# A change to a kernel

A Trainium2 kernel in raw Bass. Each change is traced through the code before it is run; then its result is given, and at the end why.

## The inputs

From the reference program:

~~~python
kernel_name = 'mk_conv_preact_d2_conv_nhwc192_r2_d35baf'
~~~

The reference program's inputs, by name, type and shape:

~~~text
x: float32 [2, 128, 128, 96]
L0_conv_w_qkv: float32 [1, 1, 96, 288]
L0_conv_b_qkv: float32 [288]
L0_conv_w_dw: float32 [3, 3, 1, 288]
L0_conv_b_dw: float32 [288]
L0_conv_temperature: float32 [1, 4, 1, 1]
L0_conv_w_out: float32 [1, 1, 96, 96]
L0_conv_b_out: float32 [96]
~~~

## The kernel

This version passes the check below. Parts that the changes do not touch are left out, as marked.

~~~python
from contextlib import ExitStack
import concourse.bass as bass
from concourse import mybir
ALU = mybir.AluOpType
ACT = mybir.ActivationFunctionType
X = mybir.AxisListType.X
F32 = mybir.dt.float32
F16 = mybir.dt.float16
BF16 = mybir.dt.bfloat16
I32 = mybir.dt.int32
U32 = mybir.dt.uint32
P = 128
B, H, W, C = 2, 128, 128, 96
# ... lines 14 to 16 left out
GN = 32
# ... lines 18 to 21 left out
MG = 16
MC = 8
KK = 9
MR = MC * KK
HM, WM = W - 2, C - 2
ROUND = 1.5 * 2.0 ** 23
BIG = 1.0e30
TWO_ONES = 0x3C003C00
PADW = W + 2
XCR = C + 6
QROWS = 32
# ... lines 33 to 38 stand in the diff
    def done(self, ins):
        self.n += 1
        ins.then_inc(self.sem, 1)
        return self.n
    def then_wait(self, ins):
        self.eng.wait_ge(self.sem, self.done(ins))
def chunk_stats(nc, img, row, stats, q, groups):
    for g in groups:
        last = nc.vector.bn_stats(stats[:, g, bass.ds(q, 1), :].rearrange("p a s -> p (a s)"),
                                  img[:, bass.ds(row, QROWS), GC * g:GC * g + GC])
    return last
def group_stats_local(nc, c, stats, part, dev):
    parts = stats[:].rearrange("p g q (e s) -> p g (q e) s", s=3)
    m, v = parts[:, :, :, 1], parts[:, :, :, 2]
    c.then_wait(nc.vector.tensor_reduce(part[:, 0, :], m, X, ALU.add))
    nc.vector.tensor_reduce(part[:, 1, :], v, X, ALU.add)
    c.then_wait(nc.vector.tensor_scalar(part[:, 0, :], part[:, 0, :], 0.5 / NQ, None, ALU.mult))
    c.then_wait(nc.vector.tensor_tensor(dev[:], m, part[:, 0, :].unsqueeze(2).to_broadcast([P, GN, 2 * NQ]),
                                        ALU.subtract))
    c.then_wait(nc.vector.tensor_tensor(dev[:], dev[:], dev[:], ALU.mult))
    c.then_wait(nc.vector.tensor_reduce(part[:, 2, :], dev[:], X, ALU.add))
    c.then_wait(nc.vector.scalar_tensor_tensor(part[:, 1, :], part[:, 2, :], float(QROWS * GC // 2),
                                               part[:, 1, :], ALU.mult, ALU.add))
    c.then_wait(nc.vector.tensor_scalar(part[:, 1, :], part[:, 1, :], 1.0 / (H * GC), None, ALU.mult))
def group_stats(nc, dve, c, stats, dev, part, ps, mom, ready, summed, rooted):
# ... lines 64 to 68 left out
    c.then_wait(nc.vector.tensor_tensor(part[:, 0, :], part[:, 0, :], mom[:, 0, :], ALU.subtract))
    c.then_wait(nc.vector.tensor_tensor(part[:, 0, :], part[:, 0, :], part[:, 0, :], ALU.mult))
    c.then_wait(nc.vector.tensor_tensor(part[:, 1, :], part[:, 1, :], part[:, 0, :], ALU.add))
# ... lines 72 to 74 left out
def group_stats_sums(nc, pe, k, part, ps, ready, summed):
    for step, line in ((0, 3), (1, 1)):
        pe.wait_ge(ready, step + 1)
        nc.tensor.matmul(ps[:, step, :], k["mean_ones"][:, :], part[:, line, :], start=True,
# ... lines 79 to 83 left out
def stack_weights(eng, hi, lo, wa, wb, wc, sem, sem_c):
    def move(dst, src, sem):
        eng.dma_start(dst, src).then_inc(sem, 16)
# ... lines 87 to 91 left out
    for dx in range(3):
        move(wc[32 * dx:32 * dx + 32], by_dx(hi, slice(64, C), dx), sem_c)
        move(wc[C + dx:C + dx + 1], by_dx(hi, slice(C, CV), dx), sem_c)
        move(wc[C + 3 + dx:C + 4 + dx], by_dx(lo, slice(C, CV), dx), sem_c)
def prepare(nc, k, ins, x, img):
    with ExitStack() as ctx:
        sb = lambda n, s, d: ctx.enter_context(nc.sbuf_tensor(n, s, d))
        sem = lambda n: ctx.enter_context(nc.semaphore(n))
        w_aug = sb("w_aug", [CV, 3 * C], F32)
        dw_all = sb("dw_all", [CV, KK, 3 * C], F32)
        b_dw = sb("b_dw_row", [CV, 3 * C], F32)
        w_full = sb("w_full", [CV, KK, 3 * C], F32)
        wqk_hi = sb("wqk_hi", [CV, KK, 2 * C], F16)
        wqk_lo = sb("wqk_lo", [CV, KK, 2 * C], F16)
# ... lines 106 to 115 left out
        def _(sp):
# ... lines 117 to 119 left out
            sp.dma_start(dw_all[0:C].rearrange("p t o -> p (t o)"), w_dw.to_broadcast([C, KK * 3 * C])
# ... lines 121 to 125 left out
            for h in range(HEADS):
                sp.dma_start(k["temp"][HC * h:HC * h + HC, :],
                             ins["temperature"].rearrange("a h b c -> (a b c) h")[:, h:h + 1]
                             .to_broadcast([HC, 1])).then_inc(weights_in, 16)
# ... lines 130 to 137 left out
        def _(pool):
            nc.gpsimd.memset(k["ident"][:, :], 0.0)
            nc.gpsimd.memset(k["same_head"][:, :], 0.0)
            nc.gpsimd.memset(k["order3"][:], 0.0)
            nc.gpsimd.memset(k["same_block"][:, :], 1.0)
# ... lines 143 to 148 left out
            nc.gpsimd.iota(plane_i[:, :], [[0, 1]], base=0, channel_multiplier=1)
            nc.gpsimd.iota(iota_i[:, :], [[1, 32]], base=0, channel_multiplier=0).then_inc(zeroed, 1)
            pool.wait_ge(zeroed, 1)
            nc.gpsimd.affine_select(k["ident"][:, :], k["ident"][:, :], [[-1, P]], ALU.not_equal, 1.0,
                                    base=0, channel_multiplier=1)
            for j in range(3):
                nc.gpsimd.affine_select(k["order3"][:, j, :], k["order3"][:, j, :], [[-1, MC], [-MC, 3], [-3 * MC, 3]],
                                        ALU.not_equal, 1.0, base=-3 * MC * j, channel_multiplier=1)
            nc.gpsimd.affine_select(k["same_head"][:, :], k["same_head"][:, :], [[-HC, HEADS], [0, HC]],
                                    ALU.is_ge, -BIG, base=0, channel_multiplier=1)
            nc.gpsimd.affine_select(k["same_block"][:, :], k["same_block"][:, :], [[-MC, KK], [0, MC]],
                                    ALU.is_ge, 0.0, base=0, channel_multiplier=1)
            nc.gpsimd.affine_select(k["group_planes"][:, :], k["group_planes"][:, :], [[1, P]],
                                    ALU.is_ge, 0.0, base=0, channel_multiplier=-MC).then_inc(zeroed, 1)
            pool.wait_ge(zeroed, 2)
            nc.gpsimd.affine_select(k["group_planes"][:, :], k["group_planes"][:, :], [[-1, P]],
                                    ALU.is_ge, 0.0, base=MC - 1, channel_multiplier=MC)
            nc.gpsimd.affine_select(k["same_head"][:, :], k["same_head"][:, :], [[HC, HEADS], [0, HC]],
                                    ALU.is_ge, -BIG, base=HC - 1, channel_multiplier=-1)
            nc.gpsimd.affine_select(k["same_block"][:, :], k["same_block"][:, :], [[MC, KK], [0, MC]],
                                    ALU.is_ge, 0.0, base=MC - 1, channel_multiplier=-1).then_inc(pooled, 1)
        @block.vector
        def _(dve):
            c = Count(dve, dve_own)
            dve.wait_ge(pooled, 1)
            nc.vector.tensor_scalar(k["minus_ident"][:, :], k["ident"][:, :], -1.0, None, ALU.mult)
            nc.vector.tensor_copy(k["ident16"][:, :], k["ident"][:, :])
            nc.vector.tensor_copy(k["iota"][:, :], iota_i[:, :])
            nc.vector.tensor_copy(k["group_base"][:, :], plane_i[:, :])
            nc.vector.tensor_reduce(k["own"][:, :], k["ident"][0:MR, 0:MR].rearrange("p (j d) -> p d j", d=MC), X,
                                    ALU.add)
            c.then_wait(nc.vector.tensor_scalar(plane_i[:, :], plane_i[:, :], MC - 1, None, ALU.bitwise_and))
            plane_f = k["plane_f"]
            c.then_wait(nc.vector.tensor_copy(plane_f[:, :], plane_i[:, :]))
            nc.vector.tensor_scalar(k["group_base"][:, :], k["group_base"][:, :], plane_f[:, :], float(PLANE),
                                    ALU.subtract, ALU.mult)
            for half_ in range(2):
# ... lines 186 to 195 stand in the diff
                                                .unsqueeze(1).to_broadcast([CV, 3, 3, 3 * C]), ALU.mult))
            c.then_wait(nc.vector.tensor_tensor(w_full[C:CV, 4, :], w_full[C:CV, 4, :], b_dw[C:CV, :], ALU.add))
            dve.sem_inc(made, 1)
            dve.wait_ge(rounded, 1)
            nc.vector.scalar_tensor_tensor(wqk_lo[:], w_full[:, :, 0:2 * C], WSCALE, wqk_hi[:], ALU.mult,
                                           ALU.subtract).then_inc(split, 1)
# ... lines 202 to 209 left out
        def _(act):
            act.wait_ge(made, 1)
            nc.scalar.activation(wqk_hi[:], w_full[:, :, 0:2 * C], ACT.Copy, scale=WSCALE).then_inc(rounded, 1)
        @block.tensor
        def _(pe):
            pe.wait_ge(pooled, 1)
            pe.wait_ge(made, 1)
            for t in range(KK):
                last = nc.tensor.transpose(ps_wv[:, t // 5, (t % 5) * CV:(t % 5) * CV + CV],
                                           w_full[:, t, 2 * C:3 * C], k["ident"][0:CV, 0:CV])
            last.then_inc(turned, 1)
ATT_SEMS = ("stat_ready", "stat_summed", "stat_rooted", "a_dve", "padded", "ones_made", "ones_in", "turned",
            "normed", "hi_done", "lo_done", "mom_row", "mom_col", "conv_done", "qk_lo", "gram_done",
            "gram_out", "att", "att_pe", "att_act", "wf_split", "wf_in", "outs", "evac",
            "sq_made", "sq_added", "ones_below", "wfc_in") \
    + ("rows_ready0", "rows_ready1", "parts_in0", "parts_in1")
def attention(nc, b, k, x, img, x1_dram, x1_out, sems):
    UNITS = H // 4
    PAIRS = H // 2
    TOP = 12
    MOVES = 6
    with ExitStack() as ctx:
        sb = lambda n, s, d: ctx.enter_context(nc.sbuf_tensor(f"{n}{b}", s, d))
        psum = lambda n, s: ctx.enter_context(nc.psum_tensor(f"{n}{b}", s, F32))
        xa = sb("xa", [P, H + 2, PADW], F16)
        xb = sb("xb", [P, H + 2, PADW], F16)
        xc = sb("xc", [XCR, H + 2, PADW], F16)
# ... lines 237 to 245 left out
        gram = sb("gram", [C, 3 * C], F32)
# ... lines 247 to 250 left out
        wf = sb("wf", [CV, KK, C], F32)
        wf_hi = sb("wf_hi", [CV, KK, C], F16)
        wf_lo = sb("wf_lo", [CV, KK, C], F16)
        wfa, wfb = sb("wfa", [P, KK, C], F16), sb("wfb", [P, KK, C], F16)
        wfc = sb("wfc", [XCR, 3, C], F16)
        ps = [psum(f"ps_a{j}_", [P, 512]) for j in range(2)]
# ... lines 257 to 259 left out
        (stat_ready, stat_summed, stat_rooted, dve_own, padded, ones_made, ones_in, turned, normed, hi_done, lo_done,
         mom_row, mom_col, conv_done, qk_lo, gram_done, gram_out, att, att_pe, att_act, wf_split, wf_in,
         outs, evac, sq_made, sq_added,
         ones_below, wfc_in) = (
            sems[n] for n in ATT_SEMS[:28])
        rows_ready = [sems[f"rows_ready{j}"] for j in range(2)]
        parts_in = [sems[f"parts_in{j}"] for j in range(2)]
# ... lines 267 to 269 left out
        def _(sp):
# ... lines 271 to 300 left out
            shift_ones(TOP * PADW - 2, (H + 2) * PADW - 2, ones_below)
# ... lines 302 to 309 left out
            for q in range(NQ):
                sp.wait_ge(evac, (q + 1) * (QROWS // 4))
                rows = slice(QROWS * q, QROWS * q + QROWS)
# ... lines 313 to 315 left out
        def _(pool):
            nc.gpsimd.memset(low[:].rearrange("p s y x -> p (s y x)").bitcast(U32), 0).then_inc(ones_made, 1)
            pool.wait_ge(ones_made, 1)
            def ones(first, end, made):
# ... lines 320 to 322 left out
                border = xc[C:CV, 0, :] if first == 0 else xc[C:CV, H + 1, :]
                nc.gpsimd.memset(border, 0.0)
                rows = slice(max(first, 1), min(end, H + 1))
# ... lines 326 to 330 left out
            for t, n in ((xa, P), (xb, P), (xc, C)):
                for row in (0, H + 1):
                    last = nc.gpsimd.memset(t[0:n, row, :], 0.0)
            for col in (0, W + 1):
                last = nc.gpsimd.memset(xa[0:C, 1:H + 1, col:col + 1], 0.0)
            nc.gpsimd.memset(sq_sum[:, :], 0.0).then_inc(padded, 1)
            pool.wait_ge(padded, 1)
            ones(TOP, H + 2, 3)
            def add_squares(u, s, first=False):
# ... lines 340 to 342 left out
                nc.gpsimd.tensor_tensor(sq_sum[:, :], sq_sum[:, :], squares[:, s, :], ALU.add
# ... lines 344 to 351 left out
        def _(dve):
            c = Count(dve, dve_own)
            group_stats(nc, dve, c, k["stats"], k["dev"], part, ps_s, mom, stat_ready, stat_summed, stat_rooted)
            c.then_wait(nc.vector.tensor_copy(mom_c[0:1].rearrange("p m (g j) -> p m g j", j=GC),
                                              mom[0:1].unsqueeze(3).to_broadcast([1, 2, GN, GC])))
# ... lines 357 to 360 left out
            def norm(u, s, first=False):
# ... lines 362 to 365 left out
                nc.vector.tensor_scalar(z[:, s, :], ps_w[0:C, s, :], mom_t[:, 0:1], mom_t[:, 1:2], ALU.subtract,
                                        ALU.mult).then_inc(normed, 1)
# ... lines 368 to 374 left out
            def qk_low(u, s):
                dve.wait_ge(sq_made, u + 1)
                nc.vector.tensor_tensor(qk[:, s, :, 2 * C:4 * C],
                                        ps[s][:, 0:4 * C].rearrange("p (r o) -> p r o", r=2),
                                        qk[:, s, :, 0:2 * C], ALU.subtract).then_inc(qk_lo, 1)
# ... lines 380 to 391 left out
            dve.wait_ge(gram_out, 1)
            g = lambda j: gram[:, j * C:j * C + C]
            c.then_wait(nc.vector.tensor_tensor(sc[:, :], g(0), g(1), ALU.add))
            c.then_wait(nc.vector.tensor_tensor(sc[:, :], sc[:, :], g(2), ALU.add))
# ... lines 396 to 399 left out
            c.then_wait(nc.vector.tensor_tensor(small[:, 6:7], small[:, 5:6], k["temp"][:, :], ALU.mult))
# ... lines 401 to 404 left out
            c.then_wait(nc.vector.tensor_reduce(small[:, 7:8], sc[:, :], X, ALU.max))
            c.then_wait(nc.vector.tensor_scalar(small[:, 8:9], small[:, 7:8], -1.0, None, ALU.mult))
# ... lines 407 to 409 left out
            c.then_wait(nc.vector.tensor_scalar(probs[:, :], probs[:, :], small[:, 10:11], None, ALU.mult))
            dve.sem_inc(att, 1)
            dve.wait_ge(att_act, 4)
            c.then_wait(nc.vector.tensor_tensor(wf[C:CV, 4, :], wf[C:CV, 4, :], k["b_out"][C:CV, :], ALU.add))
            dve.sem_inc(att, 1)
            dve.wait_ge(att_act, 5)
            nc.vector.scalar_tensor_tensor(wf_lo[:], wf[:], WSCALE, wf_hi[:], ALU.mult, ALU.subtract
                                           ).then_inc(wf_split, 1)
            def add_rows(u, s):
                dve.wait_ge(outs, u + 1)
                rows = img[:, bass.ds(u * 4, 4), :]
                nc.vector.scalar_tensor_tensor(rows, ps[s][:, 0:4 * C].rearrange("p (y c) -> p y c", c=C),
                                               1.0 / WSCALE, rows, ALU.mult, ALU.add).then_inc(evac, 1)
            PER = QROWS // 4
            for j in range(PER):
                add_rows(j, j % 2)
            with dve.Fori(1, NQ) as q:
                dve.wait_ge(evac, q * PER)
                for j in range(PER):
                    add_rows(q * PER + j, j % 2)
                    chunk_stats(nc, img, q * QROWS - QROWS, k["stats"], q - 1,
                                range(GN // PER * j, GN // PER * (j + 1)))
            dve.wait_ge(evac, UNITS)
            c.then_wait(chunk_stats(nc, img, H - QROWS, k["stats"], NQ - 1, range(GN)))
        @block.scalar
        def _(act):
            group_stats_root(nc, act, k, ps_s, mom, stat_summed, stat_rooted)
            def high(u, s):
                act.wait_ge(normed, u + 1)
                nc.scalar.activation(xa[0:C, bass.ds(u * 4 + 1, 4), 1:W + 1],
                                     z[:, s, :].rearrange("p (y x) -> p y x", x=W), ACT.Copy).then_inc(hi_done, 1)
            def qk_high(u, s, first=False):
# ... lines 442 to 444 left out
                nc.scalar.activation(qk[:, s, :, 0:2 * C], ps[s][:, 0:4 * C].rearrange("p (r o) -> p r o", r=2),
                                     ACT.Copy)
# ... lines 447 to 463 left out
            nc.scalar.activation(gram[:, :], ps_g[0][0:C, 0:3 * C], ACT.Copy).then_inc(gram_out, 1)
            act.wait_ge(gram_done, PAIRS + 2)
            nc.scalar.activation(small[:, 2:4], ps_g[1][0:C, 0:2], ACT.Sqrt, scale=float(P)).then_inc(att_act, 1)
# ... lines 467 to 470 left out
            nc.scalar.activation(mix[:, :], ps[1][0:C, 0:C], ACT.Copy).then_inc(att_act, 1)
            act.wait_ge(att_pe, 3)
            nc.scalar.activation(wf[:, 0:5, :], ps_w[0:CV, 0, 0:5 * C].rearrange("p (t o) -> p t o", o=C), ACT.Copy)
            nc.scalar.activation(wf[:, 5:9, :], ps_w[0:CV, 1, 0:4 * C].rearrange("p (t o) -> p t o", o=C),
                                 ACT.Copy).then_inc(att_act, 1)
            act.wait_ge(att, 4)
            nc.scalar.activation(wf_hi[:], wf[:], ACT.Copy, scale=WSCALE).then_inc(att_act, 1)
        @block.tensor
        def _(pe):
            def turn(u, s, first=False):
# ... lines 481 to 484 left out
                for r in range(4):
                    last = nc.tensor.transpose(ps_w[0:C, s, r * W:r * W + W], img[:, 4 * u + r, :], k["ident"][:, :])
                last.then_inc(turned, 1)
            def conv(bank, y, rows, wa, wb, wc, n, sem_):
                for r in range(rows):
                    out = bank[:, r * n:r * n + n]
                    for t, (dy, dx) in enumerate(TAPS):
# ... lines 492 to 517 left out
            for j in range(2):
                last = nc.tensor.matmul(ps[0][0:C, j:j + 1], mom_c[0:1, j, :], k["ident"][0:1, 0:1], start=True,
# ... lines 520 to 561 left out
            nc.tensor.transpose(ps[0][0:C, 0:C], sc[:, :], k["ident"][0:C, 0:C]).then_inc(att_pe, 1)
# ... lines 563 to 566 left out
            for t in range(KK):
# ... lines 568 to 579 left out
            for r in range(4):
                for t, (dy, dx) in enumerate(TAPS):
# ... lines 582 to 586 left out
                    mm(r, xc[:, r + dy, 0:W], wfc[:, dy, :])
            nc.tensor.matmul(ps[0][:, 0:4 * C], k["zeros"][:, 0:P], k["zeros"][:, 0:4 * C], start=False, stop=True,
                             skip_group_check=True).then_inc(outs, 1)
            conv_out(1, 1, True)
            for u in range(2, UNITS):
                conv_out(u, u % 2)
GRAM_SEMS = ("m_ready", "m_summed", "m_rooted", "m_dve", "m_cleared", "m_normed", "m_hi", "m_lo", "turned_h", "turned_l",
             "out_h", "out_l", "chunk_done", "f_out", "grams_out", "post_pe", "post_act", "picks", "picks_spread",
             "pick_pe")
def motif_grams(nc, b, k, img, f_dram, x1_out, att_sems, sems):
    CHUNK = 24
    COLS = CHUNK + 2
    PIECE = 12
    PIECES = C // PIECE
    UNITS = C // 2
    PER_PIECE = PIECE // 2
    PER_CHUNK = CHUNK // 2
    BLOCKS = 31
    XP = W + 2
    TCOLS = MG * COLS * CK
    LAG = 2
    with ExitStack() as ctx:
        sb = lambda n, s, d: ctx.enter_context(nc.sbuf_tensor(f"{n}{b}", s, d))
# ... lines 610 to 612 left out
        part = sb("m_part", [P, 4, GN], F32)
        mom = sb("m_mom", [P, 2, GN], F32)
        g_half = sb("g_half", [CW, MG, CW], F32)
        g_turn = sb("g_turn", [MR, MG, MR], F32)
        g_all = sb("g_all", [MR, MG, MR], F32)
# ... lines 618 to 624 stand in the diff
        sel = sb("sel", [MG, 6, KK], F32)
        block_picks = sb("block_picks", [MG, 3, KK], F32)
        both = sb("both", [P, 2, 3, KK], F32)
        bank = [ctx.enter_context(nc.psum_tensor(f"ps_m{j}_{b}", [P, 512], F32)) for j in range(8)]
        acc, ps_hi, ps_lo = bank[0:4], bank[4:6], bank[6:8]
        ps_s, ps_t, ps_a = bank[7], bank[4:7], bank[0:2]
        (ready, summed, rooted, own, cleared, normed, hi_done, lo_done, turn_hi, turn_lo, out_hi, out_lo, chunk_done,
         f_out, gram_out, post_pe, post_act, picks, picks_spread, pick_pe) = (sems[n] for n in GRAM_SEMS)
        PER = 6
        sums = lambda: ps_s[:, 0:2 * GN].rearrange("p (a g) -> p a g", g=GN)
        piece = lambda j: img[:, :, PIECE * j:PIECE * j + PIECE]
        half = lambda j, h: split[j % 2][:, h, 0:W, :]
        six = lambda t: t[:].bitcast(F16)[0:HM, 0:6 * P].rearrange("p (j g c) -> p j g c", g=MG, c=MC)
        def columns(t, col):
            v = t[0:HM, 0:TCOLS].rearrange("p (g j c) -> p j g c", g=MG, c=MC)
            return v[:, 3 * col:3 * col + 6]
        def places(u):
            q = min(u // PER_CHUNK, C // CHUNK - 1)
            at = [(q, 2 * u - CHUNK * q)]
            return ([(q - 1, CHUNK)] if u == PER_CHUNK * q and q > 0 else []) + at
        block = ctx.enter_context(nc.Block())
        @block.sync
        def _(sp):
# ... lines 648 to 651 left out
            for q in range(NQ):
                rows = slice(QROWS * q, QROWS * q + QROWS)
                sp.dma_start(f_dram[:, QROWS * C * q:QROWS * C * (q + 1)],
                             img[:, rows, :].rearrange("p a c -> p (a c)")).then_inc(f_out, 16)
            sp.wait_ge(f_out, 16 * NQ)
        @block.gpsimd
        def _(pool):
# ... lines 659 to 662 left out
            for j in range(PIECES):
                pool.wait_ge(hi_done, j + 1)
                nc.gpsimd.tensor_tensor(half(j, 1), piece(j), half(j, 0), ALU.subtract).then_inc(lo_done, 1)
        @block.scalar
        def _(act):
            group_stats_root(nc, act, k, sums(), mom, summed, rooted)
            def high(j):
# ... lines 670 to 672 left out
                nc.scalar.activation(half(j, 0), piece(j), ACT.Copy).then_inc(hi_done, 1)
            def out(u):
                act.wait_ge(turn_hi, u + 1)
                for q, col in places(u):
                    if q < 2:
                        act.wait_ge(cleared, q + 1)
                    else:
                        act.wait_ge(chunk_done, q - 1)
                    last = nc.scalar.activation(columns(turned_hi[q % 2], col), six(ps_hi[u % 2]), ACT.Copy)
                last.then_inc(out_hi, 1)
            high(0)
            high(1)
            for u in range(UNITS):
# ... lines 686 to 703 stand in the diff
            for j in range(4):
                nc.tensor.matmul(acc[j][:, 0:4 * CW], k["zeros"][:, 0:P], k["zeros"][:, 0:4 * CW], start=True,
                                 stop=False, skip_group_check=True)
            def turn(u):
                if u % PER_PIECE == 0:
# ... lines 709 to 714 left out
                        c_, ki = 2 * u + j // 3, j % 3
                        last = nc.tensor.transpose(ps[u % 2][:].bitcast(F16)[:, P * j:P * j + P],
                                                   split[(u // PER_PIECE) % 2][:, h, ki:ki + W, c_ % PIECE],
                                                   k["ident16"][:, :])
                    last.then_inc(done, 1)
# ... lines 720 to 731 stand in the diff
                                                turned_hi[s][:, a:a + P], t[:, a:a + CW], start=False, stop=False,
# ... lines 733 to 738 stand in the diff
                for j in range(3):
                    nc.tensor.matmul(ps_t[j][0:MR, 0:PER * MR], k["zeros"][:, 0:MR], k["zeros"][:, 0:PER * MR],
                                     start=True, stop=False, skip_group_check=True)
                for g in range(MG):
                    a = (g * COLS + WM - 1 - (C - CHUNK)) * CK
                    out = ps_t[g // PER][0:MR, (g % PER) * MR:(g % PER) * MR + MR]
                    for t in (turned_hi[1], turned_lo[1]):
                        nc.tensor.matmul(out.rearrange("r (p i j) -> r p i j", i=3, j=3), t[:, a:a + MR],
                                         turned_hi[1][:, a:a + MR].rearrange("x (j i p) -> x p i j", i=3, j=3),
                                         start=False, stop=False, skip_group_check=True)
            m = 0
            for u in range(UNITS):
                turn(u)
                while m < BLOCKS and first_need(m) <= u - LAG:
# ... lines 753 to 763 stand in the diff
                                            start=False, stop=(j == 2), skip_group_check=True)
                if g % PER == PER - 1 or g == MG - 1:
                    last.then_inc(post_pe, 1)
            order = k["order3"][0:MR, 0, :]
            for g in range(MG):
                if g % PER == 0:
                    pe.wait_ge(post_act, g // PER + 1)
                out = ps_t[g // PER][0:MR, (g % PER) * MR:(g % PER) * MR + MR]
                nc.tensor.matmul(out, g_turn[:, g, :], order, start=True, stop=False)
# ... lines 773 to 781 stand in the diff
            nc.tensor.matmul(ps_s[:, 0:3 * KK], k["group_planes"][:, :],
                             block_picks[:].rearrange("g v j -> g (v j)"), start=True, stop=True
                             ).then_inc(picks_spread, 1)
        @block.vector
        def _(dve):
            c = Count(dve, own)
            group_stats(nc, dve, c, k["stats"], k["dev"], part, sums(), mom, ready, summed, rooted)
            def norm(j):
                for g in range(PIECE // GC * j, PIECE // GC * (j + 1)):
                    fg = img[:, :, GC * g:GC * g + GC]
                    last = nc.vector.tensor_scalar(fg, fg, mom[:, 0, g:g + 1], mom[:, 1, g:g + 1], ALU.subtract,
                                                   ALU.mult)
                last.then_inc(normed, 1)
            def out(u):
                dve.wait_ge(turn_lo, u + 1)
                for q, col in places(u):
                    if q < 2:
                        dve.wait_ge(cleared, q + 1)
                    else:
                        dve.wait_ge(chunk_done, q - 1)
                    last = nc.vector.tensor_scalar(columns(turned_lo[q % 2], col), six(ps_lo[u % 2]), 2.0, None,
                                                   ALU.mult)
                last.then_inc(out_lo, 1)
            dve.wait_ge(x1_out, 16 * NQ)
            norm(0)
            norm(1)
            for u in range(UNITS):
# ... lines 809 to 855 stand in the diff
            c.then_wait(nc.vector.scalar_tensor_tensor(cu, ge, -1.0, jj, ALU.add, ALU.add))
            c.then_wait(nc.vector.tensor_scalar(t1, ku, 3.0, None, ALU.is_ge))
            c.then_wait(nc.vector.tensor_scalar(t2, ku, 6.0, None, ALU.is_ge))
            c.then_wait(nc.vector.tensor_tensor(kui, t1, t2, ALU.add))
            c.then_wait(nc.vector.scalar_tensor_tensor(in_plane, kui, float(C - 3), ku, ALU.mult, ALU.add))
            dve.sem_inc(picks, 1)
            dve.wait_ge(picks_spread, 1)
            c.then_wait(nc.vector.tensor_tensor(
                both[:], ps_s[:, 0:3 * KK].rearrange("p (v j) -> p v j", j=KK)
                .unsqueeze(1).to_broadcast([P, 2, 3, KK]),
# ... lines 866 to 873 stand in the diff
    PRODS, RNDS = 4, 3
    with ExitStack() as ctx:
        sb = lambda n, s, d: ctx.enter_context(nc.sbuf_tensor(f"{n}{b}", s, d))
        sem = lambda n: ctx.enter_context(nc.semaphore(f"{n}{b}"))
        near = sb("near", [P, SLOTS, NR * C], F32)
        near2 = sb("near2", [P, SLOTS, NR * C], F32)
        fc = sb("fc", [P, SLOTS, R * C], F32)
        x1c = sb("x1c", [P, SLOTS, R * C], F32)
        prod = sb("prod", [P, PRODS, R, WM], F32)
        rnd_m = sb("rnd_m", [P, 2, R, WM], F32)
        rnd = sb("rnd", [P, RNDS, R, WM], F32)
        over = sb("over", [P, 2, R, WM], BF16)
        if b + 1 < B:
            x_next = sb("x_next", [P, 2 * QROWS, C], F32)
            next_in = [sem(f"next_in{j}_") for j in range(2)]
# ... lines 889 to 895 stand in the diff
         fold) = (
            sem(n) for n in ("t_dve", "scaled", "indexed", "edged", "prod_v", "prod_p", "rm_done",
                             "rnd_done", "over_done", "acc_done", "out_ready", "fold"))
        stored, near_in, near2_in, fc_in, x1_in = ([sem(f"{n}{j}_") for j in range(SLOTS)]
                                                   for n in ("stored", "near_in", "near2_in", "fc_in", "x1_in"))
        moved = [sem(f"moved{s}_") for s in range(2)]
        steps = [(2 * m + s, sh) for m in range(N // 2) for sh in range(KK) for s in range(2)]
        number = {st: n for n, st in enumerate(steps)}
# ... lines 904 to 910 stand in the diff
        def product_inputs(eng, n):
            i, sh = steps[n]
            s = i % SLOTS
            if sh == 0:
                eng.wait_ge(near_in[s], 16 * (i // SLOTS + 1))
                eng.wait_ge(fc_in[s], 16 * (i // SLOTS + 1))
                eng.wait_ge(edged, 2 if i == N - 1 else 1)
# ... lines 918 to 921 left out
        def product(vec, n):
# ... lines 923 to 925 left out
            nv = near[:, s, :].rearrange("p (r c) -> p r c", c=C)[:, 2 - dy:2 - dy + R, 0:WM]
            return vec.tensor_tensor(prod[:, n % PRODS], fv, nv, ALU.mult)
        def run(i):
            a = (first_row(i) - (R * i - 2)) * C
            return slice(a, a + (last_row(i) - first_row(i)) * C + WM)
# ... lines 931 to 933 left out
        def _(sp):
            def load_rows(dst, src, i, sem_):
                sp.dma_start(dst[:, i % SLOTS, :], src[:, R * i * C:(R * i + R) * C]).then_inc(sem_[i % SLOTS], 16)
# ... lines 937 to 943 left out
            def store(i):
                sp.wait_ge(out_ready, i + 1)
                sp.dma_start(out_p[:, R * i * C:(R * i + R) * C], x1c[:, i % SLOTS, :]
# ... lines 947 to 952 left out
            for n, (i, sh) in enumerate(steps):
                if sh >= 1:
# ... lines 955 to 957 left out
                    sp.dma_start(near[MC - sh:P:MC, i % SLOTS, run(i)], near2[MC - sh:P:MC, i % SLOTS, run(i)]
                                 ).then_inc(moved[i % 2], 16)
                if sh == 5 and i + 2 < N:
                    if i >= 2:
                        product_made(sp, number[(i - 2, KK - 1)])
                        product_made(sp, number[(i - 2, KK - 2)])
# ... lines 964 to 973 left out
                if sh == 4 and i + 2 < N:
# ... lines 975 to 977 left out
            for i in range(N - 2, N):
                store(i)
            for j in range(SLOTS):
                sp.wait_ge(stored[j], 16 * (N // SLOTS))
        @block.gpsimd
        def _(pool):
            def gather(i, second):
                s = i % SLOTS
                pool.indirect_dma_start(
                    (near2 if second else near)[:, s, run(i)], None, f_dram.rearrange("y (e o) -> (y e) o", o=1),
                    bass.IndirectOffsetOnAxis(ap=index[:, second, i:i + 1], axis=0)
                ).then_inc((near2_in if second else near_in)[s], 16)
            nc.gpsimd.memset(near[:, 0, 0:2 * C], 0.0).then_inc(edged, 1)
            pool.wait_ge(indexed, 1)
# ... lines 992 to 994 left out
            for n, (i, sh) in enumerate(steps):
                if sh in (1, 3) and i + 2 < N:
                    if sh == 1 and i >= 2:
                        product_made(pool, number[(i - 2, KK - 1)])
                        product_made(pool, number[(i - 2, KK - 2)])
                    if sh == 1 and i + 2 == N - 1:
                        nc.gpsimd.memset(near[:, (i + 2) % SLOTS, R * C:NR * C], 0.0).then_inc(edged, 1)
# ... lines 1002 to 1004 left out
                    product(nc.gpsimd, n).then_inc(prod_p, 1)
        @block.vector
        def _(dve):
            c = Count(dve, own)
# ... lines 1009 to 1019 stand in the diff
                                           ALU.mult, ALU.add).then_inc(scaled, 1)
            dve.wait_ge(scaled, 1)
            def overshoot(n):
                sh = steps[n][1]
# ... lines 1024 to 1026 left out
                nc.vector.scalar_tensor_tensor(over[:, n % 2], prod[:, n % PRODS], scale[:, sh:sh + 1],
                                               rnd[:, n % RNDS], ALU.mult, ALU.is_lt).then_inc(over_done, 1)
            def finish(i):
# ... lines 1030 to 1034 left out
                nc.vector.tensor_tensor(v, v, acc[i % 2][:, :, 0:BR * C], ALU.add).then_inc(out_ready, 1)
            def own_patches(i):
# ... lines 1037 to 1041 left out
                top, end = (2 if i == 0 else 0), (R - 2 if i == N - 1 else R)
                rows = [(slice(top, end), 3.0)]
                rows += [(slice(r, r + 1), r + 1.0) for r in range(top)]
                rows += [(slice(r, r + 1), float(R - r)) for r in range(end, R)]
                for r, in_rows in rows:
                    for cols, in_cols in ((slice(2, C - 2), 3.0), (slice(0, C, C - 1), 1.0),
                                          (slice(1, C - 1, C - 3), 2.0)):
                        last = nc.vector.scalar_tensor_tensor(xv[:, r, cols], fv[:, r, cols], in_rows * in_cols,
                                                              xv[:, r, cols], ALU.mult, ALU.add)
                last.then_inc(fold, 1)
            def stats_share(n):
                q, part = (n - STATS_AT) // STATS_PER, (n - STATS_AT) % STATS_PER
                if 0 <= q < NQ:
                    if part == 0:
                        dve.wait_ge(next_in[q % 2], 64 * (q // 2 + 1))
                    groups = range(GN * part // STATS_PER, GN * (part + 1) // STATS_PER)
                    last = chunk_stats(nc, x_next, QROWS * (q % 2), k["stats"], q, groups)
# ... lines 1059 to 1074 left out
            finish(N - 2)
            finish(N - 1)
# ... lines 1077 to 1079 left out
        def _(act):
            act.wait_ge(scaled, 1)
            for n, (i, sh) in enumerate(steps):
# ... lines 1083 to 1093 left out
        def _(pe):
            for n, (i, sh) in enumerate(steps):
                dx = TAPS[sh][1]
                bank = acc[i % 2]
                if sh == 0:
                    if i >= 2:
                        pe.wait_ge(out_ready, i - 1)
                    for m in range(R // BR):
# ... lines 1102 to 1105 left out
                for m in range(R // BR):
                    nc.tensor.matmul(o(m), k["ident"][:, :], rnd[:, n % RNDS, BR * m:BR * m + BR, :], start=False,
                                     stop=False, skip_group_check=True)
                pe.wait_ge(over_done, n + 1)
                for m in range(R // BR):
                    last = nc.tensor.matmul(o(m), k["minus_ident"][:, :], over[:, n % 2, BR * m:BR * m + BR, :],
                                            start=False, stop=(sh == KK - 1), skip_group_check=True)
                last.then_inc(acc_done, 1)
def build(nc, x, w_qkv, b_qkv, w_dw, b_dw, temperature, w_out, b_out, out):
    f_dram = [nc.dram_tensor(f"f_planes{b}", (H, PLANE), F32).ap() for b in range(B)]
    x1_dram = [nc.dram_tensor(f"x1_planes{b}", (H, PLANE), F32).ap() for b in range(B)]
    ins = dict(w_qkv=w_qkv, b_qkv=b_qkv, w_dw=w_dw, b_dw=b_dw, temperature=temperature, w_out=w_out, b_out=b_out)
    with ExitStack() as ctx:
        sb = lambda n, s, d: ctx.enter_context(nc.sbuf_tensor(n, s, d))
        k = dict(
            ident=sb("ident", [P, P], F32), minus_ident=sb("minus_ident", [P, P], BF16),
            zeros=sb("zeros_k", [P, 4 * CW], BF16), mean_ones=sb("mean_ones", [P, P], F32),
            eps=sb("eps", [P, 1], F32), plus_round=sb("plus_round", [P, 1], F32),
            minus_round=sb("minus_round", [P, 1], F32), group_planes=sb("group_planes", [MG, P], F32),
            own_block=sb("own_block", [P, 2, KK], F32), pick=sb("pick", [P, 2, 3], F32),
# ... lines 1126 to 1132 stand in the diff
            wv_t=sb("wv_t", [C, KK, CV], F32),
        )
        x1_out = [ctx.enter_context(nc.semaphore(f"x1_out{b}")) for b in range(B)]
        gram_sems = {n: ctx.enter_context(nc.semaphore(n)) for n in GRAM_SEMS}
        att_sems = {n: ctx.enter_context(nc.semaphore(n)) for n in ATT_SEMS}
        for b in range(B):
            with nc.sbuf_tensor(f"img{b}", [P, H, C], F32) as img:
# ... lines 1140 to 1146 left out
def kernel(**inputs):
# ... lines 1148 to 1157 left out
    out = nc.dram_tensor("out_0", (B, H, W, C), F32, kind="ExternalOutput").ap()
# ... lines 1159 to 1161 left out
~~~

## The check

Each version is built for the chip and then run in the instruction-level simulator with its race detector on. The run must end, and the outputs must be finite and agree with the reference within bounds. A version can fail by a data race, a semaphore race, a deadlock, NaN or inf, wrong values, a read of memory that it has not written, or a refusal by the build. The simulator fills memory that was never written with NaN and refuses most reads of bytes that still belong to an earlier tile.

## Change 1, to the kernel above

~~~diff
--- before.py
+++ after.py
@@ -33,6 +33,10 @@
 NQ = H // QROWS
 CK = 3 * MC
 CW = 5 * CK
+SLAB = 16
+SLABS = H // SLAB
+def first_row(i):
+    return max(SLAB * i - 2, 0)
 class Count:
     def __init__(self, eng, sem):
         self.eng, self.sem, self.n = eng, sem, 0
@@ -186,10 +190,17 @@
                 nc.vector.tensor_scalar(k["own_block"][:, half_, :], k["iota"][:, 0:KK], -float(half_),
                                         plane_f[:, :], ALU.add, ALU.is_equal)
             for s in range(KK):
-                last = nc.vector.tensor_scalar(k["second_block"][:, s:s + 1], plane_f[:, :], float(MC - s), None,
-                                               ALU.is_ge)
+                last = nc.vector.tensor_scalar(k["second_block"][:, s:s + 1], plane_f[:, :], float(MC - s), 1.0 / MC,
+                                               ALU.is_ge, ALU.mult)
             c.then_wait(last)
-            nc.vector.tensor_scalar(k["first_part"][:, :], k["second_block"][:, :], -1.0, 1.0, ALU.mult, ALU.add)
+            nc.vector.tensor_scalar(k["first_part"][:, :], k["second_block"][:, :], -1.0, 1.0 / MC, ALU.mult, ALU.add)
+            nc.vector.tensor_scalar(k["iota_less"][:, :], k["iota"][:, 0:KK], -float(MC), None, ALU.add)
+            nc.vector.tensor_scalar(k["own_big"][:], k["own"][:, :].unsqueeze(1).to_broadcast([MR, MG, MC]), BIG, None,
+                                    ALU.mult)
+            for i in range(SLABS):
+                last = nc.vector.tensor_scalar(k["row_base"][:, i:i + 1], k["group_base"][:, :],
+                                               float(first_row(i) * C), None, ALU.add)
+            c.then_wait(last)
             dve.wait_ge(weights_in, 16 * 11)
             taps = lambda t, order_: t[:].rearrange(f"p ({order_}) o -> p u v o", u=3)
             c.then_wait(nc.vector.tensor_tensor(taps(w_full, "u v"), taps(dw_all, "v u"), w_aug[:].unsqueeze(1)
@@ -618,7 +629,6 @@
         blk = sb("blk", [MR, MG, MC], F32)
         tmp = sb("tmp", [MR, MG, MC], F32)
         d2 = sb("d2", [MR, MG, MC], F32)
-        sqc = sb("sqc", [MR, MG], F32)
         mn = sb("mn", [MR, MG], F32)
         nnt = sb("nnt", [MG, MR], F32)
         eq2 = sb("eq2", [MG, MR], F32)
@@ -686,18 +696,16 @@
                 out(u)
                 if u % PER_PIECE == PER_PIECE - 1 and u // PER_PIECE + 2 < PIECES:
                     high(u // PER_PIECE + 2)
-            act.wait_ge(chunk_done, C // CHUNK)
-            for j in range(2):
-                last = nc.scalar.activation(g_half[:, 4 * j:4 * j + 4, :], acc[j][0:CW, 0:4 * CW]
-                                            .rearrange("p (g r) -> p g r", r=CW), ACT.Copy)
-            last.then_inc(gram_out, 1)
-            for step, dst in enumerate((g_turn, g_all)):
-                for j in range(3):
-                    n = min(PER, MG - PER * j)
-                    act.wait_ge(post_pe, 3 * step + j + 1)
-                    nc.scalar.activation(dst[:, PER * j:PER * j + n, :],
-                                         ps_t[j][0:MR, 0:n * MR].rearrange("p (g r) -> p g r", r=MR),
-                                         ACT.Copy).then_inc(post_act, 1)
+            for j in (0, 2):
+                act.wait_ge(chunk_done, C // CHUNK + j // 2)
+                nc.scalar.activation(g_half[:, 4 * j:4 * j + 4, :], acc[j][0:CW, 0:4 * CW]
+                                     .rearrange("p (g r) -> p g r", r=CW), ACT.Copy).then_inc(gram_out, 1)
+            for j in range(3):
+                n = min(PER, MG - PER * j)
+                act.wait_ge(post_pe, j + 1)
+                nc.scalar.activation(g_turn[:, PER * j:PER * j + n, :],
+                                     ps_t[j][0:MR, 0:n * MR].rearrange("p (g r) -> p g r", r=MR),
+                                     ACT.Copy).then_inc(post_act, 1)
         @block.tensor
         def _(pe):
             group_stats_sums(nc, pe, k, part, sums(), ready, summed)
@@ -720,12 +728,13 @@
             def first_need(m):
                 q = min(m // 8, 3)
                 return min(3 * m + 5, CHUNK * q + COLS - 1, C - 1) // 2
-            def gram(m):
+            def gram(m, groups=range(MG)):
                 q = min(m // 8, 3)
                 s, at = q % 2, 3 * m - CHUNK * q
+                last = None
                 pe.wait_ge(out_hi, first_need(m) + 1)
                 pe.wait_ge(out_lo, first_need(m) + 1)
-                for g in range(MG):
+                for g in groups:
                     a = (g * COLS + at) * CK
                     for t in (turned_hi[s], turned_lo[s]):
                         last = nc.tensor.matmul(acc[g // 4][:, CW * (g % 4):CW * (g % 4) + CW],
@@ -733,6 +742,7 @@
                                                 skip_group_check=True)
                 if m % 8 == 7 or m == BLOCKS - 1:
                     last.then_inc(chunk_done, 1)
+                return m
             def last_column():
                 pe.wait_ge(out_hi, UNITS)
                 pe.wait_ge(out_lo, UNITS)
@@ -753,11 +763,12 @@
                     gram(m)
                     m += 1
             last_column()
-            while m < BLOCKS:
-                gram(m)
-                m += 1
-            pe.wait_ge(gram_out, 2)
+            for side in range(2):
+                for m_ in range(m, BLOCKS):
+                    gram(m_, range(8 * side, 8 * side + 8))
             for g in range(MG):
+                if g in (0, 8):
+                    pe.wait_ge(gram_out, 2 if g == 0 else 4)
                 for j in range(3):
                     last = nc.tensor.matmul(ps_t[g // PER][0:MR, (g % PER) * MR:(g % PER) * MR + MR],
                                             g_half[:, g, CK * j:CK * j + MR], k["order3"][:, j, :],
@@ -773,9 +784,11 @@
                 last = nc.tensor.matmul(out, order, g_turn[:, g, :], start=False, stop=True)
                 if g % PER == PER - 1 or g == MG - 1:
                     last.then_inc(post_pe, 1)
+            nc.tensor.matmul(ps_a[0][0:MR, 0:MG * MC], k["ident"][0:MR, 0:MR],
+                             k["own_big"][:].rearrange("p g d -> p (g d)"), start=True, stop=False)
             pe.wait_ge(pick_pe, 1)
             nc.tensor.matmul(ps_a[0][0:MR, 0:MG * MC], k["same_block"][:, :],
-                             tmp[:].rearrange("p g d -> p (g d)"), start=True, stop=True).then_inc(post_pe, 1)
+                             tmp[:].rearrange("p g d -> p (g d)"), start=False, stop=True).then_inc(post_pe, 1)
             pe.wait_ge(pick_pe, 2)
             nc.tensor.transpose(ps_a[1][0:MG, 0:MR], mn[:, :], k["ident"][0:MR, 0:MR]).then_inc(post_pe, 1)
             pe.wait_ge(picks, 1)
@@ -809,47 +822,45 @@
                 if u % PER_PIECE == 0 and u // PER_PIECE + 2 < PIECES:
                     norm(u // PER_PIECE + 2)
                 out(u)
-            dve.wait_ge(chunk_done, C // CHUNK)
-            for j in range(2, 4):
-                last = nc.vector.tensor_copy(g_half[:, 4 * j:4 * j + 4, :], acc[j][0:CW, 0:4 * CW]
-                                             .rearrange("p (g r) -> p g r", r=CW))
-            last.then_inc(gram_out, 1)
-            dve.wait_ge(post_act, 6)
-            c.then_wait(nc.vector.tensor_tensor(g_all[:], g_all[:], k["same_block"][:, :].unsqueeze(1)
-                                                .to_broadcast([MR, MG, MR]), ALU.mult))
-            c.then_wait(nc.vector.tensor_reduce(blk[:], g_all[:].rearrange("p g (j d) -> p g d j", d=MC), X,
-                                                ALU.add))
+            for j in (1, 3):
+                dve.wait_ge(chunk_done, C // CHUNK + j // 2)
+                nc.vector.tensor_copy(g_half[:, 4 * j:4 * j + 4, :], acc[j][0:CW, 0:4 * CW]
+                                      .rearrange("p (g r) -> p g r", r=CW)).then_inc(gram_out, 1)
+            for j in range(3):
+                n = min(PER, MG - PER * j)
+                third = slice(PER * j, PER * j + n)
+                dve.wait_ge(post_pe, 3 + j + 1)
+                c.then_wait(nc.vector.tensor_tensor(
+                    g_all[:, third, :], ps_t[j][0:MR, 0:n * MR].rearrange("p (g r) -> p g r", r=MR),
+                    k["same_block"][:, :].unsqueeze(1).to_broadcast([MR, n, MR]), ALU.mult))
+                last = nc.vector.tensor_reduce(blk[:, third, :], g_all[:, third, :]
+                                               .rearrange("p g (j d) -> p g d j", d=MC), X, ALU.add)
+            c.then_wait(last)
             own8 = k["own"][:, :].unsqueeze(1).to_broadcast([MR, MG, MC])
-            iota8 = k["iota"][0:MR, 0:MC].unsqueeze(1).to_broadcast([MR, MG, MC])
+            iota8 = k["iota_less"][0:MR, 0:MC].unsqueeze(1).to_broadcast([MR, MG, MC])
             c.then_wait(nc.vector.tensor_tensor(tmp[:], blk[:], own8, ALU.mult))
-            c.then_wait(nc.vector.tensor_reduce(sqc[:, :], tmp[:], X, ALU.add))
             dve.sem_inc(pick_pe, 1)
             dve.wait_ge(post_pe, 7)
-            c.then_wait(nc.vector.tensor_tensor(d2[:], ps_a[0][0:MR, 0:MG * MC].rearrange("p (g d) -> p g d", d=MC),
-                                                sqc[:, :].unsqueeze(2).to_broadcast([MR, MG, MC]), ALU.add))
-            c.then_wait(nc.vector.scalar_tensor_tensor(d2[:], blk[:], -2.0, d2[:], ALU.mult, ALU.add))
-            c.then_wait(nc.vector.tensor_scalar(tmp[:], own8, BIG, None, ALU.mult))
-            c.then_wait(nc.vector.tensor_tensor(d2[:], d2[:], tmp[:], ALU.add))
+            c.then_wait(nc.vector.scalar_tensor_tensor(
+                d2[:], blk[:], -2.0, ps_a[0][0:MR, 0:MG * MC].rearrange("p (g d) -> p g d", d=MC), ALU.mult, ALU.add))
             c.then_wait(nc.vector.tensor_reduce(mn[:, :], d2[:], X, ALU.min))
             c.then_wait(nc.vector.tensor_tensor(d2[:], d2[:], mn[:, :].unsqueeze(2).to_broadcast([MR, MG, MC]),
                                                 ALU.is_equal))
-            c.then_wait(nc.vector.tensor_scalar(tmp[:], iota8, -float(MC), None, ALU.add))
-            c.then_wait(nc.vector.tensor_tensor(tmp[:], tmp[:], d2[:], ALU.mult))
+            c.then_wait(nc.vector.tensor_tensor(tmp[:], iota8, d2[:], ALU.mult))
             c.then_wait(nc.vector.tensor_reduce(mn[:, :], tmp[:], X, ALU.min))
-            c.then_wait(nc.vector.tensor_scalar(mn[:, :], mn[:, :], float(MC), None, ALU.add))
             dve.sem_inc(pick_pe, 1)
             dve.wait_ge(post_pe, 8)
             c.then_wait(nc.vector.tensor_copy(nnt[:, :], ps_a[1][0:MG, 0:MR]))
             u, ge, ku, kui, t1, t2 = (sel[:, j, :] for j in range(6))
             cu, in_plane, cm = (block_picks[:, j, :] for j in range(3))
             jj = k["iota"][0:MG, 0:KK]
+            jj_less = k["iota_less"][0:MG, 0:KK]
             c.then_wait(nc.vector.tensor_reduce(u, nnt[:, :].rearrange("p (j d) -> p j d", d=MC), X, ALU.max))
             c.then_wait(nc.vector.tensor_tensor(eq2[:, :].rearrange("p (j d) -> p j d", d=MC),
                                                 nnt[:, :].rearrange("p (j d) -> p j d", d=MC),
                                                 u.unsqueeze(2).to_broadcast([MG, KK, MC]), ALU.is_equal))
             c.then_wait(nc.vector.tensor_reduce(cm, eq2[:, :].rearrange("p (j d) -> p j d", d=MC), X, ALU.add))
-            nc.vector.tensor_scalar(cm, cm, 1.0 / MC, None, ALU.mult)
-            c.then_wait(nc.vector.tensor_tensor(t1, u, jj, ALU.subtract))
+            c.then_wait(nc.vector.tensor_tensor(t1, u, jj_less, ALU.subtract))
             c.then_wait(nc.vector.tensor_scalar(ge, t1, 0.0, None, ALU.is_ge))
             c.then_wait(nc.vector.tensor_scalar(t1, t1, float(KK), None, ALU.add))
             c.then_wait(nc.vector.scalar_tensor_tensor(ku, ge, -float(KK), t1, ALU.mult, ALU.add))
@@ -866,8 +877,8 @@
                 k["own_block"][:].unsqueeze(2).to_broadcast([P, 2, 3, KK]), ALU.mult))
             c.then_wait(nc.vector.tensor_reduce(k["pick"][:], both[:], X, ALU.add))
 def motif_terms(nc, b, k, x, f_dram, x1_dram, out, gram_sems):
-    R = 16
-    N = H // R
+    R = SLAB
+    N = SLABS
     SLOTS = 4
     NR = R + 2
     BR = 4
@@ -889,7 +900,6 @@
             next_stats = sem("next_stats")
         offset = sb("offset", [P, 2], F32)
         scale = sb("scale", [P, KK], F32)
-        index_f = sb("index_f", [P, 2, N], F32)
         index = sb("index", [P, 2, N], I32)
         acc = [ctx.enter_context(nc.psum_tensor(f"acc{s}_{b}", [P, R // BR, 512], F32)) for s in range(2)]
         (own, scaled, indexed, edged, prod_v, prod_p, rm_done, rnd_done, over_done, acc_done, out_ready,
@@ -904,7 +914,6 @@
         on_pool = [False for i, sh in steps]
         STATS_PER, STATS_AT, LOAD_AT = 13, 19, 7
         after = {i: number[(i, KK - 1)] + 1 for i in range(N)}
-        first_row = lambda i: max(R * i - 2, 0)
         last_row = lambda i: min(R * i + R - 1, HM - 1)
         def product_made(eng, n):
             eng.wait_ge(prod_p if on_pool[n] else prod_v, sum(p == on_pool[n] for p in on_pool[:n + 1]))
@@ -1009,11 +1018,9 @@
             pick = k["pick"]
             c.then_wait(nc.vector.scalar_tensor_tensor(offset[:, :], pick[:, :, 0], float(PLANE), pick[:, :, 1],
                                                        ALU.mult, ALU.add))
-            for i in range(N):
-                last = nc.vector.tensor_scalar(index_f[:, :, i], offset[:, :], k["group_base"][:, 0:1],
-                                               float(first_row(i) * C), ALU.add, ALU.add)
-            c.then_wait(last)
-            nc.vector.tensor_copy(index[:], index_f[:]).then_inc(indexed, 1)
+            nc.vector.tensor_tensor(index[:], offset[:, :].unsqueeze(2).to_broadcast([P, 2, N]),
+                                    k["row_base"][:, :].unsqueeze(1).to_broadcast([P, 2, N]), ALU.add
+                                    ).then_inc(indexed, 1)
             c.then_wait(nc.vector.tensor_scalar(scale[:, :], k["second_block"][:, :], pick[:, 1, 2:3], None,
                                                 ALU.mult))
             nc.vector.scalar_tensor_tensor(scale[:, :], k["first_part"][:, :], pick[:, 0, 2:3], scale[:, :],
@@ -1126,7 +1133,8 @@
             same_head=sb("same_head", [C, C], F32), same_block=sb("same_block", [MR, MR], F32),
             order3=sb("order3", [CW, 3, MR], F32), ident16=sb("ident16", [P, P], F16), own=sb("own8", [MR, MC], F32), iota=sb("iota", [P, 32], F32),
             group_base=sb("group_base", [P, 1], F32), plane_f=sb("plane_f", [P, 1], F32),
-            second_block=sb("second_block", [P, KK], F32), first_part=sb("first_part", [P, KK], F32),
+            iota_less=sb("iota_less", [P, KK], F32), own_big=sb("own_big", [MR, MG, MC], F32),
+            row_base=sb("row_base", [P, SLABS], F32), second_block=sb("second_block", [P, KK], F32), first_part=sb("first_part", [P, KK], F32),
             temp=sb("temp", [C, 1], F32), w_out=sb("w_out_s", [C, C], F32), b_out=sb("b_out_s", [CV, C], F32),
             wa=sb("wa", [P, KK, 2 * C], F16), wb=sb("wb", [P, KK, 2 * C], F16), wc=sb("wc", [XCR, 3, 2 * C], F16),
             stats=sb("stats", [P, GN, NQ, 6], F32), dev=sb("dev", [P, GN, 2 * NQ], F32),
~~~

### Trace

1. Hunks in order.
 - Constants: `SLAB`, `SLABS` = 8 and `first_row` move to module level.
 - `prepare`: `second_block` and `first_part` gain a factor 1/MC; `iota_less`, `own_big` and `row_base` are written on the vector queue.
 - `motif_grams`: `sqc` goes.
 - Scalar: `g_half` copies for j = 0, 2 with one `gram_out` increment each; the `g_all` copies go.
 - Tensor: `gram` takes groups, the tail runs in two sides, the `gram_out` waits become 2 and 4, and a matmul of `own_big` opens the group in bank 0.
 - Vector: copies for j = 1, 3; masking straight from `ps_t`; a shorter distance chain; an index offset of -8.
 - `motif_terms`: `R`, `N`; `index` is made in one add; `index_f` goes.
 - `build`: three new buffers.

2. Are the new `prepare` reads covered? `iota`, `own` and `group_base` are written earlier on the vector queue. The later `c.then_wait(last)` after the `second_block` loop waits for a younger instruction on that queue, which the Trainium skill, in its PSUM page, calls strict FIFO. The new ops follow that wait, and a second `c.then_wait(last)` closes them. `own_big` is [72,16,8] from `own` [72,8] broadcast. Nothing is left unwritten.

3. Does the factor 1/8 arrive once? Before, `cm` was multiplied by 1/8. Now `second_block` is 0 or 1/8, and `first_part` is 1/8 minus that. `scale` = second_block * pick[1] + first_part * pick[0], with pick line 2 holding the raw count. The product is the same. 1/8 is a power of two, so it is exact.

4. Is `row_base` right? `group_base + first_row(i)*C`, with first rows 0, 14, ..., 110. `offset + row_base` is the former sum. Indices stay below 128*12288 = 1572864, under 2^24, so fp32 is exact and the int32 output holds a whole number. `offset` is waited on through `c.then_wait`.

5. Tail of the tensor queue: how often does `chunk_done` rise? For m >= 24, `first_need(m)` is min(3m+5, 95)//2: m = 28 gives 44, m = 29 gives 46. At u = 47 the loop accepts needs up to 45, so it leaves with m = 29. Increments so far come from m = 7, 15, 23, making 3. Side 0 runs m_ = 29, 30 on groups 0-7 (banks 0, 1) and makes 4. Side 1 runs the same on groups 8-15 (banks 2, 3) and makes 5. The waits are 4 for j = 0 and 1, and 4 + 1 = 5 for j = 2 and 3. The counts meet, and banks 0 and 1 receive no further gram matmul after 4.

6. `gram_out` has four increments from two engines. Scalar: A0 (j = 0, after `chunk_done` 4), A2 (j = 2, after 5). Vector: D1 (j = 1, after 4), D3 (j = 3, after 5). The tensor queue has `pe.wait_ge(gram_out, 2 if g == 0 else 4)`. The value 2 is meant as A0 + D1. Can other increments make it? `chunk_done` 5 comes from side 1, which the tensor queue issues with no wait on `gram_out`. The scalar queue can therefore do A0 and A2 while the vector queue is still in its last `out(u)` or its j = 1 copy. No line orders D1 before A2, nor A0 before D3. The sum 2 is then also reached by A0 + A2 or D1 + D3.

7. What follows from such a meeting? With A0 + A2, groups 4 to 7 read `g_half[:, 4:8, :]`, which D1 has perhaps not written. With D1 + D3, group 0 reads `g_half[:, 0:4, :]` before A0. Does another wait close it? The loop waits again only at g = 8. The wait on `out_lo` UNITS in `last_column` covers the vector queue's `out` calls but not the copy D1. The old code had one increment per engine, and 2 was the full count, so this ambiguity is new. Timing favours the intended pair, since side 1 holds 2*8*2 = 32 matmuls, but timing is no ordering. This stays open.

8. The wait for 4 at g = 8 is the full count, so all four copies are done. Bank 0 is then free of the scalar read when the `own_big` matmul starts on it. That matmul is issued after g = 15 and has `start=True`; the second has `start=False, stop=True` on the same columns 0:128, so the bits are set and it adds. The product 1.0 * 1e30 is finite, and 0 * 1e30 is 0.

9. Is the distance still right? `same_block` against `tmp` gives the squared norm of channel d; BIG lands on the diagonal; the vector op subtracts 2*blk. The dropped `sqc` is constant along d, so the argmin is unchanged except for rounding. The op has one PSUM input, which is legal for the Vector engine. `tmp` is rewritten only after `post_pe` 7, which the second matmul increments: 3 + 3 + 1 = 7.

10. Thirds on the vector queue: `post_pe` 4, 5, 6 come after the second-step matmuls of banks 4, 5, 6. While bank 4 is read, the tensor queue writes bank 5 or 6. Later matmuls go to banks 0, 1, 7. The first-step scalar reads end before overwriting through `post_act` 1 to 3. No collision arises. The removed wait on `post_act` 6 guarded `g_all`, which the vector queue now writes itself. Each third's reduce follows its own `then_wait`, and `blk` is covered by the last one.

11. Shifted indices: `mn` holds d - 8 in -8..-1. The transpose passes it, `u` is the maximum of d - 8, and `jj_less` is j - 8, so t1 is the former u - j. `iota_less[0:72, 0:8]` lies inside [P, 9]. The values are kept.

12. Space: 512 + 32 + 36 bytes added, with `sqc` and `index_f` taken away. Growth is small.

13. Weighing: values, counts and banks hold. The one fault is the intermediate wait `gram_out >= 2`, fed by two engines whose second increments are not held back until it is met. The `g_half` read behind it is also unordered, but its cause is the semaphore, so the detector should name the ambiguous wait first. The forecast is a semaphore race; a pass remains possible if only the executed order is judged.

Verdict before the run: it fails with a semaphore race (chance of passing: 14 in 100).

### Result

The version failed with a semaphore race.

~~~text
SemaphoreRace: DVE (I-9803) increments semaphore 116:grams_out from 2 to 3 and is not ordered after PE (I-9493)'s wait for it >= 2, which can be met by Activation (I-7694) (incremented it to 2) and also by this update: on hardware the wait may pass after either.
~~~

## Trying a fix

Steps 6 and 7 found it: DVE's I-9803 raises 116:grams_out from 2 to 3, unordered after PE's I-9493 wait for 2, which Activation's I-7694 can complete. The mixed count needs one counter per copying engine; `post_act`, raised only by the scalar queue, can carry that queue's two copies.

~~~diff
--- before.py
+++ after.py
@@ -700,5 +700,5 @@
                 act.wait_ge(chunk_done, C // CHUNK + j // 2)
                 nc.scalar.activation(g_half[:, 4 * j:4 * j + 4, :], acc[j][0:CW, 0:4 * CW]
-                                     .rearrange("p (g r) -> p g r", r=CW), ACT.Copy).then_inc(gram_out, 1)
+                                     .rearrange("p (g r) -> p g r", r=CW), ACT.Copy).then_inc(post_act, 1)
             for j in range(3):
                 n = min(PER, MG - PER * j)
@@ -769,5 +769,6 @@
             for g in range(MG):
                 if g in (0, 8):
-                    pe.wait_ge(gram_out, 2 if g == 0 else 4)
+                    pe.wait_ge(gram_out, g // 8 + 1)
+                    pe.wait_ge(post_act, g // 8 + 1)
                 for j in range(3):
                     last = nc.tensor.matmul(ps_t[g // PER][0:MR, (g % PER) * MR:(g % PER) * MR + MR],
@@ -779,5 +780,5 @@
             for g in range(MG):
                 if g % PER == 0:
-                    pe.wait_ge(post_act, g // PER + 1)
+                    pe.wait_ge(post_act, g // PER + 3)
                 out = ps_t[g // PER][0:MR, (g % PER) * MR:(g % PER) * MR + MR]
                 nc.tensor.matmul(out, g_turn[:, g, :], order, start=True, stop=False)
~~~

Each counter now rises on one in-order queue: `gram_out` 1, 2 for j = 1, 3, and `post_act` 1, 2 for j = 0, 2, then 3 to 5 for the `g_turn` thirds, which the shifted waits meet. The intermediate values name definite copies, with no cycle of waits. The main risks are a left-out use of `post_act` and a fault in the shortened distance or index code that the race hid; both look small. Chance of passing: 86 in 100.

The patched version passed the check.

The run confirms that the counts and shifted waits meet, with no second fault shown; the patched version was not run on a chip. The patch cures the fault: it waits for exactly the j = 0 and j = 1 copies at g = 0 and gives up no overlap. "needs one counter per copying engine" is too strong: one counter per stage, each waited for at its full 2, would also do.

## Why change 1 failed

The rule, for increments of 1 each as here: an increment that a wait does not count is safe only when ordered after that wait, or after the increments that the wait counted. A j = 2 or j = 3 copy is neither. Before the change each engine raised `gram_out` once, after both its copies. A chip could be harmed: the Trainium skill's architecture page says engines run in parallel and synchronize only through semaphores, so the matmuls could read unwritten `g_half` groups.

The trace in hindsight. The forecast was right. Step 6 decided it by pairing the increments that reach 2; step 5's counts, 4 after side 0 and 5 after side 1, recount correctly. One clause in step 6 is false: "while the vector queue is still in its last `out(u)`". Both scalar copies wait for `chunk_done` of at least 4, whose increment follows `pe.wait_ge(out_lo, UNITS)`, so all 48 `out` calls are complete by then; only the j = 1 copy can lag. Step 7 itself says that the wait covers them. The pass of the patched version settles, for the simulator only, the doubts on values, banks and space in steps 2 to 4 and 8 to 12.

To carry over. When a change splits one completion into stages on a semaphore that two engines increment, list every set of increments that reaches each intermediate wait value, and check that any later stage's increment is ordered after that wait or after the increments that it counts.
